# A change to a kernel

A Trainium2 kernel in raw Bass. Each change is traced through the code before it is run; then its result is given, and at the end why.

## The inputs

From the reference program:

~~~python
kernel_name = 'mk_decoder_postln_d1_seqx_r4_70ca60'
~~~

The reference program's inputs, by name, type and shape:

~~~text
x: float32 [64, 256, 256]
ctx_1024: float32 [64, 77, 256]
L0_attn_Wq: float32 [256, 256]
L0_attn_bq: float32 [256]
L0_attn_Wk: float32 [256, 256]
L0_attn_bk: float32 [256]
L0_attn_Wv: float32 [256, 256]
L0_attn_bv: float32 [256]
L0_attn_Wp: float32 [256, 256]
L0_attn_bp: float32 [256]
L0_ffn_weight: float32 [256, 256]
~~~

## The kernel

This version passes the check below. Parts that the changes do not touch are left out, as marked.

~~~python
from contextlib import ExitStack
import concourse.bass as bass
from concourse import mybir
F32 = mybir.dt.float32
F32R = mybir.dt.float32r
BF16 = mybir.dt.bfloat16
ALU = mybir.AluOpType
ACT = mybir.ActivationFunctionType
AX = mybir.AxisListType
P = 128
HEADS = 16
DH = 16
QUADS = 4
PB = 2
SLOTS = 24
HW = 32
NPARTS = 6
KROWS = NPARTS * DH
LEAD = 9.5
EPS = 1e-5
LEVELS = 5
MASK_LOW, MASK_HIGH = 1, 26
KEY_EXP = [i * (MASK_HIGH - MASK_LOW) - 50 for i in range(LEVELS)]
QUERY_EXP = [MASK_HIGH - KEY_EXP[0]] + [MASK_LOW - e for e in KEY_EXP[:-1]]
def decoder_layer(nc, x, ctx_in, wq, bq, wk, bk, wv, bv, wp, bp, wf, out):
    B, S, E = x.shape
    C = ctx_in.shape[1]
    NP = B // PB
    T = S // P
    KT = PB * T
    EC = E // P
    TOK = PB * S
    CP = 80
    XBUF = 3
    SCALE = float(DH) ** -0.5
# ... lines 36 to 39 left out
    with ExitStack() as ctx:
        def sb(name, shape, dt=F32):
            return ctx.enter_context(nc.sbuf_tensor(name, shape, dt))
        def bank(name):
            return ctx.enter_context(nc.psum_tensor(name, [P, 512], F32))
        class Signal:
            def __init__(self, name, per, step=1):
                self.sem = ctx.enter_context(nc.semaphore(name))
                self.per, self.step = per, step
            def value(self, pair, k):
                return pair * (self.per * self.step) + k * self.step
        def need(eng, signal, pair, k):
            v = signal.value(pair, k)
            if isinstance(v, int) and v <= 0:
                return
            eng.wait_ge(signal.sem, v)
        def need_apart(eng, signal, pair, k):
            v = signal.value(pair, k)
            if isinstance(v, int):
                return need(eng, signal, pair, k)
            v = eng.to_reg(v)
            eng.wait_ge(cst, CONSTANTS)
            eng.wait_ge(signal.sem, v)
        ps_av, ps_head = bank("ps_av"), bank("ps_head")
        ps_tail, ps_max, ps_st = ([bank(f"{n}{i}") for i in range(2)] for n in ("ps_tail", "ps_max", "ps_st"))
        ident = sb("ident", [P, P])
# ... lines 66 to 68 left out
        xmask = sb("xmask", [P, KT, C])
# ... lines 70 to 96 left out
        ctxT = sb("ctxT", [P, PB * EC, CP])
        BLOCKS = TOK // HW
# ... lines 99 to 108 left out
        h1T = sb("h1T", [P, EC, TOK])
        sc = sb("sc", [P, KT, C])
        nmx = sb("nmx", [P, KT])
        p2 = sb("p2", [P, KT, C])
        ssum = sb("ssum", [P, KT])
        rsum = sb("rsum", [P, KT])
        p2T = sb("p2T", [C, TOK])
# ... lines 116 to 122 left out
        WQK_IN, BQK_IN, W_IN = 16 * 2, 16 * 2, 16 * 12
# ... lines 124 to 134 left out
        mm_h1T, mm_sc, mm_pT = Signal("mm_h1T", 2), Signal("mm_sc", 1), Signal("mm_pT", 1)
# ... lines 136 to 138 left out
        ynT_hi_ok, h1T_ok = Signal("ynT_hi_ok", 2), Signal("h1T_ok", 2)
        p2_ok, p2T_ok, h2T_hi_ok = Signal("p2_ok", 1), Signal("p2T_ok", 1), Signal("h2T_hi_ok", 2)
# ... lines 141 to 145 left out
        mv_ok, var_ok, rstd_ok, shift_ok = ([Signal(f"{n}{i}", 1) for i in range(3)]
                                            for n in ("mv_ok", "var_ok", "rstd_ok", "shift_ok"))
        sc_ok, nmx_ok, rsum_ok = Signal("sc_ok", 1), Signal("nmx_ok", 1), Signal("rsum_ok", 1)
        h2T_lo_ok = Signal("h2T_lo_ok", 2)
        neghi_ok, negmax_ok = Signal("neghi_ok", 4), Signal("negmax_ok", 4)
        div_ok, ynT_lo_ok = Signal("div_ok", 4), Signal("ynT_lo_ok", 2)
        sel_ok, low_ok, xres_ok = Signal("sel_ok", SLOTS), Signal("low_ok", 4), Signal("xres_ok", 1)
        cst = ctx.enter_context(nc.semaphore("cst"))
        CONSTANTS = 12 + 2 * LEVELS + KT
        mask_in = ctx.enter_context(nc.semaphore("mask_in"))
        vcst = ctx.enter_context(nc.semaphore("vcst"))
        prep_mm = ctx.enter_context(nc.semaphore("prep_mm"))
        prep_hi = ctx.enter_context(nc.semaphore("prep_hi"))
        prep_lo = ctx.enter_context(nc.semaphore("prep_lo"))
        wp_ok = ctx.enter_context(nc.semaphore("wp_ok"))
        block = ctx.enter_context(nc.Block())
        def run(eng, iteration):
            iteration(-1, load=True, head=True)
            iteration(0, load=True, head=True, main=True)
            iteration(1, load=True, head=True, main=True, tail=True)
            iteration(2, load=True, head=True, main=True, tail=True, late=True)
            for p in range(3, NP - 2):
                iteration(p, load=True, head=True, main=True, tail=True, late=True)
            iteration(NP - 2, head=True, main=True, tail=True, late=True)
            iteration(NP - 1, main=True, tail=True, late=True)
            iteration(NP, tail=True, late=True)
            iteration(NP + 1, late=True)
        STEPS = [s / 4 for s in range(4 * SLOTS)]
        MAIN_SLOTS = STEPS[::4]
        def max_unit(p, t, main, head):
            if (t + LEAD) % 1:
                return None
            n = int(t + LEAD)
            if n < SLOTS:
                return (p, n) if main else None
            return (p + 1, n - SLOTS) if head else None
        MT_SLOT = {21.5: 0, 27.5: 1, 33.75: 2, 38.25: 3}
        MT_READ_SLOT = {21.25: 0, 26.75: 1, 33.75: 2, 38.25: 3}
        MROW_SLOT = {20.5: 0, 23.25: 1, 37.25: 2, 43: 3}
        AV_SLOT = {4.5: (0, 0), 7.75: (0, 1), 13: (1, 0), 13.25: (1, 1), 18.75: (2, 0), 19.5: (2, 1),
                   22.75: (3, 0), 24.25: (3, 1)}
        Y_SLOT = {7.75: 0, 14.25: 1, 19.75: 2, 24.25: 3}
        DIV_SLOT = {14: 0, 17: 1, 20.75: 2, 24: 3}
        YNT_SLOT = {20.75: 0, 26: 1}
        YNT_HI_SLOT = {22.25: 0, 29.25: 1}
        YNT_LO_SLOT = {26.25: 0, 29: 1}
        STACK_SLOT = {13.25: (0, 0), 17: (0, 1), 17.25: (1, 1), 19.5: (1, 0), 20: (2, 0), 20.75: (2, 1),
                      21.75: (3, 0), 31: (3, 1)}
        X_SLOT = {14: 0}
        RES_SLOT = {6: 0}
        BIAS_SLOT = {3.5: 0}
        XT_SLOT = {4.25: 0, 5.5: 1}
        XT_HI_SLOT = {3.5: 0, 5.25: 1}
        XT_LO_SLOT = {4.5: 0, 5.5: 1}
        QK_SLOT = {8.25: (0, 0), 10: (0, 1), 11.25: (1, 0), 14: (1, 1)}
        QK_HI_SLOT = {8.5: (0, 0), 10.5: (0, 1), 11.5: (1, 0), 14: (1, 1)}
        QK_REST_SLOT = {7.75: (0, 0), 10.25: (0, 1), 12.25: (1, 0), 15.5: (1, 1)}
        QK_MID_SLOT = {9.5: (0, 0), 10.75: (0, 1), 15.5: (1, 0), 20: (1, 1)}
        QK_COPY_SLOT = {9: (0, 0), 10: (0, 1), 15: (1, 0), 20.25: (1, 1)}
        QK_LOW_SLOT = {9.75: (0, 0), 10: (0, 1), 17: (1, 0), 20.75: (1, 1)}
        V_SLOT = {23.25: 0, 25.5: 1}
        V_READ_SLOT = {23.75: 0, 26.25: 1}
        PROJ_SLOT = {9.25: 0, 10.25: 1}
        PROJ_READ_SLOT = {9.25: 0, 10.25: 1}
        CTXT_SLOT = {10.75: 0}
        CTXT_READ_SLOT = {10.75: 0}
        STATS_SLOT = {10: (0, 0), 10.75: (0, 1), 22: (1, 0), 22.25: (1, 1), 32.75: (2, 0), 35.25: (2, 1)}
        AGGR_SLOT = {10.75: 0, 22.25: 1, 38.25: 2}
        POW_SLOT = {11.25: 0, 23.75: 1, 40.5: 2}
        NORM_SLOT = {13: (0, 0), 13.5: (0, 1), 25: (1, 0), 25.25: (1, 1), 45.5: (2, 0), 47.5: (2, 1)}
        H1T_SLOT = {14: 0, 14.25: 1}
        H1T_READ_SLOT = {14.25: 0, 14.75: 1}
        SCORE_SLOT = {16.75: 0}
        SCORE_MAX_SLOT = {16.75: 0}
        SOFTMAX_SLOT = {17.5: 0}
        PT_SLOT = {19.75: 0}
        PT_READ_SLOT = {19.75: 0}
        RSUM_SLOT = {19.25: 0}
        XAV_SLOT = {21: 0, 21.5: 1}
        XAV_READ_SLOT = {21.25: 0, 21.5: 1}
        H2T_SLOT = {27: 0, 27.25: 1}
        H2T_HI_SLOT = {26.5: 0, 28.5: 1}
        H2T_LO_SLOT = {28.25: 0, 28.5: 1}
        FFN_SLOT = {28.5: 0, 29.5: 1}
        FFN_READ_SLOT = {29.25: 0, 30: 1}
        STORE_SLOT = {45.25: 0, 46.75: 1}
        def heads_at(p, t, main, head):
            return [(p, t + SLOTS)] * main + [(p + 1, t)] * head
        def attention_at(p, t, tail, main):
            return [(p - 1, t + SLOTS)] * tail + [(p, t)] * main
        def tails_at(p, t, tail, late):
            return [(p - 2, t + SLOTS)] * late + [(p - 1, t)] * tail
        HI, HI_COPIES = (0, 2), (slice(1, 3), slice(3, 5))
        MID, MIDS, LOW = (3, 0), (slice(3, 6, 2), slice(0, 6, 5)), (4, 1)
        @block.sync
        def _(sp):
            sp.dma_start(xt[:, 0, :, :], x_tiles[:, 0:KT, :]).then_inc(x_in[0].sem, 16)
            for i, w in enumerate((wq, wk)):
                sp.dma_start(w_raw[:, i], w.rearrange("(c p) e -> p c e", p=P)).then_inc(wqk_in.sem, 16)
            with nc.allow_non_contiguous_dma(reason="biases by partition"):
                for i, b in enumerate((bq, bk)):
                    sp.dma_start(bqk[:, i, :], b.rearrange("(c p) -> p c", p=P)).then_inc(bqk_in.sem, 16)
                for i, w in enumerate((wv, wp, wf)):
                    sp.dma_start(w_raw[:, 2 + i], w.rearrange("(c p) e -> p c e", p=P)).then_inc(w_in.sem, 16)
                bv_rows = bv.rearrange("(c r j d) -> r j d c", r=2, j=4, d=DH)
                for j in range(4):
                    for r in range(2):
                        at = HW * j + DH * r
                        sp.dma_start(bv_col[at:at + DH, :], bv_rows[r, j]).then_inc(w_in.sem, 16)
            sp.dma_start(bp_row[:, :], bp.rearrange("(a e) -> a e", a=1)).then_inc(w_in.sem, 16)
            sp.wait_ge(cst, CONSTANTS)
            for i, first in enumerate((KROWS + 2, KROWS)):
                sp.dma_start(stack[i][first:P, :, :].rearrange("p h (t c) -> p (h t) c", c=P),
                             mask_rows[i][first:P, :].unsqueeze(1).to_broadcast([P - first, HEADS * KT, P]))\
                    .then_inc(mask_in, 16)
            def row_of_maxima(q, pair):
                need_apart(sp, mT_ok, pair, q + 1)
                sp.dma_start(stack[0][KROWS:KROWS + 2, 4 * q:4 * q + 4, :], negmax_t[:, :])\
                    .then_inc(mrow_in[q].sem, 16)
# ... lines 265 to 277 left out
            def iteration(p, load=False, head=False, main=False, tail=False, late=False):
                for t in STEPS:
                    if t in X_SLOT and load:
                        need_apart(sp, z_ok[0], p + 2 - XBUF, 2)
                        sp.dma_start(xt[:, (p + 2) % XBUF, :, :], x_tiles[:, bass.ds((p + 2) * KT, KT), :])\
# ... lines 283 to 288 left out
                    for pair, a in heads_at(p, t, main, head):
                        if a in MROW_SLOT and not (pair == 0 and MROW_SLOT[a] == 0):
                            row_of_maxima(MROW_SLOT[a], pair)
                        if a in STACK_SLOT:
                            if pair == 0 and STACK_SLOT[a] == (2, 1):
                                row_of_maxima(0, 0)
                            copy_stack(*STACK_SLOT[a], pair)
# ... lines 296 to 302 left out
            for b in range(PB):
                sp.wait_ge(out_done[b].sem, 16 * NP)
        @block.gpsimd
        def _(pool):
            pool.memset(ident[:, :], 0.0).then_inc(cst, 1)
            pool.memset(ident_b[:, :], 0.0).then_inc(cst, 1)
            pool.memset(xmask[:, :, :], 0.0).then_inc(cst, 1)
            pool.memset(neg_half[:, :], -0.5).then_inc(cst, 1)
            pool.memset(ones[:, :], 1.0).then_inc(cst, 1)
# ... lines 312 to 315 left out
            pool.wait_ge(cst, 9)
            for m in (ident, ident_b):
                pool.affine_select(out=m[:, :], in_=m[:, :], compare_op=ALU.not_equal, fill=1.0, base=0,
                                   pattern=[[-1, P]], channel_multiplier=1).then_inc(cst, 1)
            mq, mk = (m[KROWS:P, :] for m in mask_rows)
# ... lines 321 to 343 left out
            def iteration(p, load=False, head=False, main=False, tail=False, late=False):
                for t in STEPS:
# ... lines 346 to 356 left out
                    if unit and unit[1] % 6 == 5:
# ... lines 358 to 364 left out
                        pool.tensor_tensor(out=hi, in0=mx, in1=zeros[:, :].rearrange("p (k j) -> p k j", j=4),
                                           op=ALU.add).then_inc(neghi_ok.sem, 1)
                        need(pool, neghi_ok, pair, q + 1)
                        pool.tensor_tensor(out=lo, in0=mx, in1=hi, op=ALU.subtract).then_inc(negmax_ok.sem, 1)
# ... lines 369 to 394 left out
                    for pair, a in tails_at(p, t, tail, late):
                        if a in BIAS_SLOT:
                            need(pool, mm_xT, pair, 2)
                            if isinstance(pair, int) and pair == 0:
                                pool.wait_ge(prep_lo, 5)
                            xb = xt[:, pair % XBUF, :, :]
                            pool.tensor_tensor(out=xb, in0=xb, in1=bias_bc[:, :].unsqueeze(1).to_broadcast([P, KT, E]),
                                               op=ALU.add).then_inc(xres_ok.sem, 1)
                        if a in POW_SLOT:
                            ln = POW_SLOT[a]
                            n = PB if pair == NP - 1 else 1
                            for b in range(n):
                                tiles = slice(KT // n * b, KT // n * (b + 1))
                                need(pool, var_ok[ln], pair, b + 1)
                                pool.tensor_tensor(out=rstd[:, ln, tiles], in0=vareps[:, ln, tiles],
                                                   in1=neg_half[:, tiles], op=ALU.pow).then_inc(rstd_ok[ln].sem, 1)
                                need(pool, rstd_ok[ln], pair, b + 1)
                                pool.tensor_tensor(out=shift[:, ln, tiles], in0=negmean[:, ln, tiles],
                                                   in1=rstd[:, ln, tiles], op=ALU.mult).then_inc(shift_ok[ln].sem, 1)
            run(pool, iteration)
        @block.scalar
        def _(act):
            def weight_high(i):
                act.wait_ge(prep_mm, i + 1 + (i >= 2))
                dst = wfT if i == 4 else wT_hi[i]
                act.activation(dst[:, :, :].rearrange("p c e -> p (c e)"), ps_tail[i % 2][:, :],
                               ACT.Copy).then_inc(prep_hi, 1)
            def normalize(pair, ln, b):
                z = ln_tiles[ln]
                need(act, shift_ok[ln], pair, b + 1 if pair == NP - 1 else 1)
                for k in (T * b, T * b + 1):
                    last = act.activation(z[:, k, :], z[:, k, :], ACT.Identity, bias=shift[:, ln, k:k + 1],
                                          scale=rstd[:, ln, k:k + 1])
                last.then_inc(norm_ok[ln].sem, 1)
            def by_chunk(tile, b):
                return tile[:, :, b * S:(b + 1) * S]
            def banked(b):
                return ps_tail[b][:, :].rearrange("p (c s) -> p c s", s=S)
            def after_attention(pair, a):
                if a in NORM_SLOT:
                    normalize(pair, *NORM_SLOT[a])
                if a in CTXT_READ_SLOT:
                    need(act, mm_ctxT, pair, 1)
                    act.activation(ctxT[:, :, 0:C],
                                   ps_tail[0][:, 0:PB * EC * CP].rearrange("p (n c) -> p n c", c=CP)[:, :, 0:C],
                                   ACT.Copy).then_inc(ctxT_ok.sem, 1)
                if a in H1T_READ_SLOT:
                    b = H1T_READ_SLOT[a]
                    need(act, mm_h1T, pair, b + 1)
                    act.activation(by_chunk(h1T, b), banked(b), ACT.Copy).then_inc(h1T_ok.sem, 1)
                if a in SOFTMAX_SLOT:
                    need(act, nmx_ok, pair, 1)
                    need(act, rsum_ok, pair - 1, 1)
                    for k in range(KT):
                        last = act.activation(p2[:, k, :], sc[:, k, :], ACT.Exp, bias=nmx[:, k:k + 1],
                                              accum_out=ssum[:, k:k + 1])
                    last.then_inc(p2_ok.sem, 1)
                if a in PT_READ_SLOT:
                    need(act, mm_pT, pair, 1)
                    act.activation(p2T[:, :], ps_tail[1][0:C, :], ACT.Copy).then_inc(p2T_ok.sem, 1)
                if a in H2T_HI_SLOT:
                    b = H2T_HI_SLOT[a]
                    need(act, mm_h2T, pair, b + 1)
                    act.activation(by_chunk(h2T_hi, b), banked(b), ACT.Copy).then_inc(h2T_hi_ok.sem, 1)
            def prepare(pair, a):
                if a in MT_READ_SLOT:
                    q = MT_READ_SLOT[a]
                    need(act, mm_mT, pair, q + 1)
                    need(act, mrow_in[(q - 1) % 4], pair - (q == 0), 1)
                    act.activation(negmax_t[:, :], ps_av[:, :].bitcast(BF16)[0:2 * 4 * KT, 0:P], ACT.Copy)\
                        .then_inc(mT_ok.sem, 1)
                if a in QK_MID_SLOT:
                    c, i = QK_MID_SLOT[a]
                    need(act, rest_ok, pair, 2 * c + i + 1)
                    act.activation(parts[i][:, c, MIDS[i], :], rest[:, i:i + 1, :].to_broadcast([P, 2, TOK]),
                                   ACT.Copy).then_inc(mid_ok.sem, 1)
                    if pair == 0 and (c, i) != (0, 0):
                        weight_high(2 * c + i + 1)
                if a in XT_HI_SLOT:
                    c = XT_HI_SLOT[a]
                    need(act, mm_xT, pair, c + 1)
                    act.activation(xT_hi[:, c, :], ps_head[:, :], ACT.Copy).then_inc(xT_hi_ok.sem, 1)
                    if pair == 0:
                        weight_high(c)
                if a in QK_HI_SLOT:
                    c, i = QK_HI_SLOT[a]
                    need(act, mm_qk, pair, 2 * c + i + 1)
                    if pair == 0 and (c, i) == (0, 0):
                        act.wait_ge(bqk_in.sem, BQK_IN)
                    for q in (2 * c, 2 * c + 1):
                        need(act, stack_in[q][i], pair - 1, stack_in[q][i].per)
                    act.activation(parts[i][:, c, HI[i], :], ps_head[:, :], ACT.Identity,
                                   bias=bqk[:, i, c:c + 1]).then_inc(qk_hi_ok.sem, 1)
                if a in V_READ_SLOT:
                    b = V_READ_SLOT[a]
                    need(act, mm_v, pair, b + 1)
                    need(act, mm_av, pair - 1, 7 + b)
                    act.activation(v_ext[:, T * b:T * b + T, :, 0:DH].rearrange("p t h d -> p (t h) d"),
                                   ps_head[:, :].rearrange("p (n d) -> p n d", d=DH),
                                   ACT.Copy).then_inc(v_ok.sem, 1)
            def iteration(p, load=False, head=False, main=False, tail=False, late=False):
                for t in STEPS:
                    if main and t in MAIN_SLOTS:
                        s = int(t)
                        q = s // 6
                        need(act, mm_st, p, s + 1)
                        need(act, mm_av, p, 2 * q - 2)
                        act.activation(probs[:, q % 2, s % 6, :], ps_st[s % 2][:, :], ACT.Exp,
                                       scale=SCALE).then_inc(exp_ok.sem, 1)
                    for pair, a in attention_at(p, t, tail, main):
                        if a in YNT_HI_SLOT:
                            c = YNT_HI_SLOT[a]
                            need(act, ynT_ok, pair, c + 1)
                            need(act, mm_proj, pair - 1, 2)
                            act.activation(ynT_hi[:, c, :], ynT[:, c, :], ACT.Copy).then_inc(ynT_hi_ok.sem, 1)
                    for pair, a in heads_at(p, t, main, head):
                        prepare(pair, a)
# ... lines 512 to 515 left out
        def _(dve):
            steps = [0]
            def step(ins):
                steps[0] += 1
                ins.then_inc(vcst, 1)
                dve.wait_ge(vcst, steps[0])
# ... lines 522 to 526 left out
            def weight_low(i):
                dve.wait_ge(prep_hi, i + 1)
                dve.tensor_tensor(out=wT_lo[i][:, :, :].rearrange("p c e -> p (c e)"), in0=ps_tail[i % 2][:, :],
                                  in1=wT_hi[i][:, :, :].rearrange("p c e -> p (c e)").bitcast(F32),
                                  op=ALU.subtract).then_inc(prep_lo, 1)
            def ternary_weights():
                dve.wait_ge(w_in.sem, W_IN)
                step(dve.tensor_reduce(wf_abs[:, :], w_raw[:, 4], axis=AX.XY, op=ALU.add,
                                       apply_absolute_value=True))
                dve.wait_ge(prep_mm, 3)
                step(dve.tensor_scalar(fscale[:, :], ps_av[:, 0:1], 1.0 / (E * E), EPS, ALU.mult, ALU.max))
                for i, half in enumerate((0.5, -0.5)):
                    step(dve.tensor_scalar(wf_half[:, i:i + 1], fscale[:, :], half, None, ALU.mult))
# ... lines 540 to 544 left out
            def by_chunk(tile, b):
                return tile[:, :, b * S:(b + 1) * S]
            def banked(b):
                return ps_tail[b][:, :].rearrange("p (c s) -> p c s", s=S)
            def aggregate(pair, ln, tiles, b):
                need_apart(dve, stats_ok[ln], pair, b + 1)
                for k in range(KT)[tiles]:
                    last = dve.bn_aggr(mv[:, ln, k, :], bnst[:, ln, k, :])
                last.then_inc(mv_ok[ln].sem, 1)
                need(dve, mv_ok[ln], pair, b + 1 if pair == NP - 1 else 1)
                dve.tensor_scalar(vareps[:, ln, tiles], mv[:, ln, tiles, 1], EPS, None, ALU.add)
                dve.tensor_scalar(negmean[:, ln, tiles], mv[:, ln, tiles, 0], -1.0, None, ALU.mult)\
                    .then_inc(var_ok[ln].sem, 1)
            def after_attention(pair, a):
                if a in H2T_LO_SLOT:
                    b = H2T_LO_SLOT[a]
                    need(dve, h2T_hi_ok, pair, b + 1)
                    dve.tensor_tensor(out=by_chunk(h2T_lo, b), in0=banked(b), in1=by_chunk(h2T_hi, b).bitcast(F32),
                                      op=ALU.subtract).then_inc(h2T_lo_ok.sem, 1)
                if a in FFN_READ_SLOT:
                    b = FFN_READ_SLOT[a]
                    need(dve, mm_ffn, pair, b + 1)
                    need(dve, out_done[b], pair - 1, 1)
                    for k in (T * b, T * b + 1):
                        last = dve.scalar_tensor_tensor(
                            out=o_sb[:, k, :], in0=ps_tail[b][:, (k % T) * E:(k % T + 1) * E],
                            scalar=fscale[:, 0:1], in1=h2[:, k, :], op0=ALU.mult, op1=ALU.add)
                    last.then_inc(z_ok[2].sem, 1)
                if a in PROJ_READ_SLOT:
                    b = PROJ_READ_SLOT[a]
                    need(dve, mm_proj, pair, b + 1)
                    need(dve, xres_ok, pair, 1)
                    dve.tensor_tensor(out=h1[:, T * b:T * b + T, :].rearrange("p t e -> p (t e)"),
                                      in0=ps_tail[b][:, :],
                                      in1=xt[:, pair % XBUF, T * b:T * b + T, :].rearrange("p t e -> p (t e)"),
                                      op=ALU.add).then_inc(z_ok[0].sem, 1)
                if a in SCORE_MAX_SLOT:
                    need(dve, mm_sc, pair, 1)
                    dve.tensor_tensor(out=sc[:, :, :],
                                      in0=ps_tail[0][:, 0:KT * CP].rearrange("p (k c) -> p k c", c=CP)[:, :, 0:C],
                                      in1=xmask[:, :, :], op=ALU.add).then_inc(sc_ok.sem, 1)
                    need(dve, sc_ok, pair, 1)
                    dve.tensor_reduce(nmx[:, :], sc[:, :, :], axis=AX.X, op=ALU.max, negate=True)\
                        .then_inc(nmx_ok.sem, 1)
                if a in RSUM_SLOT:
                    need(dve, p2_ok, pair, 1)
                    dve.reciprocal(rsum[:, :], ssum[:, :]).then_inc(rsum_ok.sem, 1)
                if a in XAV_READ_SLOT:
                    b = XAV_READ_SLOT[a]
                    need(dve, rsum_ok, pair, 1)
                    need(dve, mm_xav, pair, b + 1)
                    for k in (T * b, T * b + 1):
                        last = dve.scalar_tensor_tensor(
                            out=h2[:, k, :], in0=ps_tail[b][:, (k % T) * E:(k % T + 1) * E],
                            scalar=rsum[:, k:k + 1], in1=h1[:, k, :], op0=ALU.mult, op1=ALU.add)
                    last.then_inc(z_ok[1].sem, 1)
                if a in STATS_SLOT:
                    ln, b = STATS_SLOT[a]
                    need(dve, z_ok[ln], pair, 1 + b)
                    for k in (T * b, T * b + 1):
                        last = dve.bn_stats(bnst[:, ln, k, :], ln_tiles[ln][:, k, :])
                    last.then_inc(stats_ok[ln].sem, 1)
                    if pair == NP - 1:
                        aggregate(pair, ln, slice(T * b, T * b + T), b)
                if a in AGGR_SLOT:
                    ln = AGGR_SLOT[a]
                    if pair != NP - 1:
                        aggregate(pair, ln, slice(0, KT), 1)
            def prepare(pair, a):
                if a in XT_LO_SLOT:
                    c = XT_LO_SLOT[a]
                    need(dve, xT_hi_ok, pair, c + 1)
                    dve.tensor_tensor(out=xT_lo[:, c, :], in0=ps_head[:, :], in1=xT_hi[:, c, :].bitcast(F32),
# ... lines 618 to 620 left out
                if a in QK_REST_SLOT:
# ... lines 622 to 625 left out
                    dve.scalar_tensor_tensor(out=rest[:, i, :], in0=ps_head[:, :], scalar=bqk[:, i, c:c + 1],
                                             in1=parts[i][:, c, HI[i], :], op0=ALU.add, op1=ALU.subtract)\
                        .then_inc(rest_ok.sem, 1)
                    if pair == 0:
# ... lines 630 to 633 left out
            def iteration(p, load=False, head=False, main=False, tail=False, late=False):
                for t in STEPS:
                    unit = max_unit(p, t, main, head)
                    if unit:
# ... lines 638 to 642 left out
                        m = rowmax[:, q % 2, b]
                        out, cols = (m[:, 0, :], P) if u == 0 else (m[:, 1, 2 * u - 2:2 * u], S)
                        dve.tensor_reduce(out, ps_max[n % 2][:, :].rearrange("p (j c) -> p j c", c=cols),
                                          axis=AX.X, op=ALU.max, negate=True).then_inc(max_ok.sem, 1)
                    for pair, a in attention_at(p, t, tail, main):
                        if a in Y_SLOT:
# ... lines 649 to 651 left out
                            dve.transpose(y_raw[:, q % 2].rearrange("p k r -> p (k r)"), ps_av[:, :])\
                                .then_inc(y_ok.sem, 1)
                            if pair == 0 and q == 0:
                                dve.wait_ge(prep_mm, 7)
                                dve.tensor_copy(bias_bc[:, :], ps_tail[1][:, 0:E]).then_inc(prep_lo, 1)
                            need(dve, y_ok, pair, q + 1)
                            dve.reciprocal(rden[:, q % 2, :], y_raw[:, q % 2, :, DH]).then_inc(rden_ok.sem, 1)
# ... lines 659 to 670 left out
        def _(pe):
            def three_passes(dst, st_hi, st_lo, mv_hi, mv_lo, chunks):
                n = 0
                for c in range(chunks):
                    for a, m in ((st_hi, mv_hi), (st_hi, mv_lo), (st_lo, mv_hi)):
                        last = pe.matmul(dst, a(c), m(c), start=(n == 0), stop=(n == 3 * chunks - 1))
                        n += 1
                return last
            pe.wait_ge(cst, 11)
            def transpose_weights(i, src):
                for ci in range(EC):
                    for co in range(EC):
                        last = pe.transpose(ps_tail[i % 2][:, ci * E + co * P:ci * E + co * P + P],
                                            src[:, co, ci * P:(ci + 1) * P], ident[:, :])
                last.then_inc(prep_mm, 1)
            def fill(n):
                for _ in range(n):
                    pe.transpose(ps_max[0][:, 0:P], ident[:, :], ident[:, :])
            def first_xT(c):
                if c == 0:
                    pe.wait_ge(wqk_in.sem, WQK_IN)
                    transpose_weights(0, w_raw[:, 0])
                    transpose_weights(1, w_raw[:, 1])
                else:
                    fill(5)
            def first_qk(n):
                if n == 1:
                    fill(6)
                elif n == 2:
                    pe.wait_ge(vcst, 4)
                    pe.matmul(ps_av[:, 0:1], ones[:, :], wf_abs[:, :], start=True, stop=True).then_inc(prep_mm, 1)
                    pe.wait_ge(w_in.sem, W_IN)
                    pe.wait_ge(prep_lo, 1)
# ... lines 704 to 712 left out
            def bias_row():
                pe.wait_ge(prep_lo, 4)
                n = 0
                for c in range(EC):
                    for part in (wT_hi[3], wT_lo[3]):
                        pe.matmul(ps_tail[1][:, 0:E], bv_bc[:, c, :], part[:, c, :].bitcast(F32),
                                  start=(n == 0), stop=False)
                        n += 1
                pe.matmul(ps_tail[1][:, 0:E], ones[0:1, :], bp_row[:, :], start=False, stop=True).then_inc(prep_mm, 1)
            def after_attention(pair, a):
                if a in H2T_SLOT:
                    b = H2T_SLOT[a]
                    if pair == NP - 1:
                        fill(16 if b == 0 else 6)
                    need(pe, norm_ok[1], pair, b + 1)
                    transpose_batch(h2, b).then_inc(mm_h2T.sem, 1)
                if a in FFN_SLOT:
                    b = FFN_SLOT[a]
                    if pair == NP - 1:
                        fill(3)
                    need(pe, h2T_lo_ok, pair, b + 1)
                    for t in range(T):
                        tok = slice((T * b + t) * P, (T * b + t + 1) * P)
                        n = 0
                        for c in range(EC):
                            for part in (h2T_hi, h2T_lo):
                                last = pe.matmul(ps_tail[b][:, t * E:(t + 1) * E], part[:, c, tok], wfT[:, c, :],
                                                 start=(n == 0), stop=(n == 2 * EC - 1))
                                n += 1
                    last.then_inc(mm_ffn.sem, 1)
                if a in PROJ_SLOT:
                    b = PROJ_SLOT[a]
                    if pair == 0 and b == 0:
                        pe.wait_ge(prep_hi, 5)
                        pe.wait_ge(prep_lo, 5)
                    need(pe, ynT_lo_ok, pair, 2)
                    need(pe, z_ok[2], pair - 1, b + 1)
                    for t in range(T):
                        tok = slice((T * b + t) * P, (T * b + t + 1) * P)
                        last = three_passes(ps_tail[b][:, t * E:(t + 1) * E],
                                            lambda c: ynT_hi[:, c, tok], lambda c: ynT_lo[:, c, tok],
                                            lambda c: wT_hi[3][:, c, :], lambda c: wT_lo[3][:, c, :], EC)
                    last.then_inc(mm_proj.sem, 1)
                if a in CTXT_SLOT:
                    need(pe, ctx_landed, pair, 1)
                    need(pe, z_ok[0], pair, 1)
                    for b in range(PB):
                        for c in range(EC):
                            n = b * EC + c
                            last = pe.transpose(ps_tail[0][:, n * CP:n * CP + C],
                                                ctx_sb[:, b, c * P:(c + 1) * P], ident[0:C, 0:C])
                    last.then_inc(mm_ctxT.sem, 1)
                if a in H1T_SLOT:
                    b = H1T_SLOT[a]
                    if pair == NP - 1:
                        fill(10 if b == 0 else 3)
                    need(pe, norm_ok[0], pair, b + 1)
                    if b == 0:
                        need(pe, ctxT_ok, pair, 1)
                    transpose_batch(h1, b).then_inc(mm_h1T.sem, 1)
                if a in SCORE_SLOT:
                    if pair == NP - 1:
                        fill(3)
                    need(pe, h1T_ok, pair, 2)
                    for k in range(KT):
                        for c in range(EC):
                            last = pe.matmul(ps_tail[0][:, k * CP:k * CP + C], h1T[:, c, k * P:(k + 1) * P],
                                             ctxT[:, (k // T) * EC + c, 0:C], start=(c == 0), stop=(c == EC - 1))
                    last.then_inc(mm_sc.sem, 1)
                if a in PT_SLOT:
                    if pair == NP - 1:
                        fill(8)
                    need(pe, p2_ok, pair, 1)
                    for k in range(KT):
                        last = pe.transpose(ps_tail[1][0:C, k * P:(k + 1) * P], p2[:, k, :], ident[:, :])
                    last.then_inc(mm_pT.sem, 1)
                if a in XAV_SLOT:
                    b = XAV_SLOT[a]
                    if pair == NP - 1:
                        fill(3)
                    need(pe, p2T_ok, pair, 1)
                    for t in range(T):
                        k = T * b + t
                        last = pe.matmul(ps_tail[b][:, t * E:(t + 1) * E], p2T[:, k * P:(k + 1) * P],
                                         ctx_sb[:, b, :], start=True, stop=True)
                    last.then_inc(mm_xav.sem, 1)
            def transpose_batch(src, b):
                for c in range(EC):
                    for t in range(T):
                        last = pe.transpose(ps_tail[b][:, (c * T + t) * P:(c * T + t + 1) * P],
                                            src[:, T * b + t, c * P:(c + 1) * P], ident[:, :])
                return last
            def attend(pair, q, b):
                need(pe, sel_ok, pair, 6 * q + 3 * b + 3)
                if q == 0:
                    need(pe, v_ok, pair, b + 1)
                if b == 0:
                    need(pe, y_ok, pair, q)
                    if q < 3 or not (isinstance(pair, int) and pair == NP - 1):
                        need(pe, mT_ok, pair, q + 2)
                for kb in range(T):
                    for j in range(4):
                        if kb == 0:
                            pr = probs[:, q % 2, 3 * b + j // 2, S * (j % 2):S * (j % 2) + S]
                        else:
                            pr = probs[:, q % 2, 3 * b + 2, P * j:P * j + P]
                        last = pe.matmul(ps_av[HW * j:HW * j + HW, b * S + kb * P:b * S + S],
                                         v_ext[:, T * b + kb, 4 * q + j, :], pr,
                                         start=(kb == 0), stop=(kb == 1), skip_group_check=True,
                                         tile_position=(0, HW * j))
                last.then_inc(mm_av.sem, 1)
                if pair == 0 and (q, b) == (0, 1):
                    bias_row()
            def prepare(pair, a):
# ... lines 827 to 832 left out
                if a in XT_SLOT:
                    c = XT_SLOT[a]
                    if pair == 0 and c == 0:
                        fill(7)
                    if c == 0:
                        need(pe, x_in[pair % XBUF], pair // XBUF, 1)
                        need(pe, v_ok, pair - 1, 2)
                    else:
                        need(pe, xT_lo_ok, pair, 1)
                    for k in range(KT):
                        last = pe.transpose(ps_head[:, k * P:(k + 1) * P], xt[:, pair % XBUF, k, c * P:(c + 1) * P], ident[:, :])
                    last.then_inc(mm_xT.sem, 1)
                    if pair == 0:
                        first_xT(c)
                if a in QK_SLOT:
                    c, i = QK_SLOT[a]
                    n = 2 * c + i + 1
                    if pair == 0 and n <= 2:
                        pe.wait_ge(prep_lo, n)
                    if n == 1:
                        need(pe, xT_lo_ok, pair, 2)
                    else:
                        need(pe, rest_ok, pair, n - 1)
                    out_c = slice(c * P, (c + 1) * P)
                    three_passes(ps_head[:, :],
                                 lambda k: wT_hi[i][:, k, out_c], lambda k: wT_lo[i][:, k, out_c],
# ... lines 859 to 861 left out
                if a in V_SLOT:
                    b = V_SLOT[a]
                    if b == 0:
                        need(pe, rest_ok, pair, 4)
                    else:
                        need(pe, v_ok, pair, 1)
                    for tile in range(T):
                        tok = slice((T * b + tile) * P, (T * b + tile + 1) * P)
                        last = three_passes(ps_head[:, tile * E:(tile + 1) * E],
                                            lambda c: xT_hi[:, c, tok], lambda c: xT_lo[:, c, tok],
                                            lambda c: wT_hi[2][:, c, :], lambda c: wT_lo[2][:, c, :], EC)
                    last.then_inc(mm_v.sem, 1)
            def iteration(p, load=False, head=False, main=False, tail=False, late=False):
                for t in STEPS:
                    if main and t in MAIN_SLOTS:
                        s = int(t)
                        q, b, u = s // 6, s // 3 % 2, s % 3
# ... lines 879 to 881 left out
                        t0 = b * S
                        for j in (range(4) if u == 2 else range(2 * u, 2 * u + 2)):
                            h = 4 * q + j
                            if u == 2:
                                keys, queries, at = slice(t0 + P, t0 + S), slice(t0 + P, t0 + S), P * j
                            else:
                                keys, queries, at = slice(t0, t0 + P), slice(t0, t0 + S), S * (j % 2)
# ... lines 889 to 922 left out
_INS = ["x", "ctx_1024", "L0_attn_Wq", "L0_attn_bq", "L0_attn_Wk", "L0_attn_bk", "L0_attn_Wv", "L0_attn_bv",
        "L0_attn_Wp", "L0_attn_bp", "L0_ffn_weight"]
def kernel(**inputs):
# ... lines 926 to 931 left out
    for name in _INS:
        a = _np.ascontiguousarray(inputs[name])
        arrays[f"in_{name}"] = a
        args.append(nc.dram_tensor(f"in_{name}", a.shape, _mybir.dt.from_np(a.dtype), kind="ExternalInput").ap())
    shape = inputs["x"].shape
    args.append(nc.dram_tensor("out_0", shape, _mybir.dt.float32, kind="ExternalOutput").ap())
# ... lines 938 to 941 left out
~~~

## The check

Each version is built for the chip and then run in the instruction-level simulator with its race detector on. The run must end, and the outputs must be finite and agree with the reference within bounds. A version can fail by a data race, a semaphore race, a deadlock, NaN or inf, wrong values, a read of memory that it has not written, or a refusal by the build. The simulator fills memory that was never written with NaN and refuses most reads of bytes that still belong to an earlier tile.

## Change 1, to the kernel above

~~~diff
--- before.py
+++ after.py
@@ -229,6 +229,8 @@
         FFN_SLOT = {28.5: 0, 29.5: 1}
         FFN_READ_SLOT = {29.25: 0, 30: 1}
         STORE_SLOT = {45.25: 0, 46.75: 1}
+        def halves(pair):
+            return [(0, (0, 1)), (1, (2, 3))] if pair == NP - 1 else [(0, (0, 1, 2, 3))]
         def heads_at(p, t, main, head):
             return [(p, t + SLOTS)] * main + [(p + 1, t)] * head
         def attention_at(p, t, tail, main):
@@ -443,15 +445,18 @@
                     need(act, mm_h1T, pair, b + 1)
                     act.activation(by_chunk(h1T, b), banked(b), ACT.Copy).then_inc(h1T_ok.sem, 1)
                 if a in SOFTMAX_SLOT:
-                    need(act, nmx_ok, pair, 1)
                     need(act, rsum_ok, pair - 1, 1)
-                    for k in range(KT):
-                        last = act.activation(p2[:, k, :], sc[:, k, :], ACT.Exp, bias=nmx[:, k:k + 1],
-                                              accum_out=ssum[:, k:k + 1])
-                    last.then_inc(p2_ok.sem, 1)
+                    for b, tiles in halves(pair):
+                        need(act, nmx_ok, pair, b + 1)
+                        for k in tiles:
+                            last = act.activation(p2[:, k, :], sc[:, k, :], ACT.Exp, bias=nmx[:, k:k + 1],
+                                                  accum_out=ssum[:, k:k + 1])
+                        last.then_inc(p2_ok.sem, 1)
                 if a in PT_READ_SLOT:
-                    need(act, mm_pT, pair, 1)
-                    act.activation(p2T[:, :], ps_tail[1][0:C, :], ACT.Copy).then_inc(p2T_ok.sem, 1)
+                    for b, tiles in halves(pair):
+                        need(act, mm_pT, pair, b + 1)
+                        cols = slice(P * tiles[0], P * tiles[-1] + P)
+                        act.activation(p2T[:, cols], ps_tail[1][0:C, cols], ACT.Copy).then_inc(p2T_ok.sem, 1)
                 if a in H2T_HI_SLOT:
                     b = H2T_HI_SLOT[a]
                     need(act, mm_h2T, pair, b + 1)
@@ -579,15 +584,17 @@
                                       in1=xt[:, pair % XBUF, T * b:T * b + T, :].rearrange("p t e -> p (t e)"),
                                       op=ALU.add).then_inc(z_ok[0].sem, 1)
                 if a in SCORE_MAX_SLOT:
-                    need(dve, mm_sc, pair, 1)
-                    dve.tensor_tensor(out=sc[:, :, :],
-                                      in0=ps_tail[0][:, 0:KT * CP].rearrange("p (k c) -> p k c", c=CP)[:, :, 0:C],
-                                      in1=xmask[:, :, :], op=ALU.add).then_inc(sc_ok.sem, 1)
-                    need(dve, sc_ok, pair, 1)
-                    dve.tensor_reduce(nmx[:, :], sc[:, :, :], axis=AX.X, op=ALU.max, negate=True)\
-                        .then_inc(nmx_ok.sem, 1)
+                    for b, tiles in halves(pair):
+                        k = slice(tiles[0], tiles[-1] + 1)
+                        need(dve, mm_sc, pair, b + 1)
+                        dve.tensor_tensor(out=sc[:, k, :],
+                                          in0=ps_tail[0][:, 0:KT * CP].rearrange("p (k c) -> p k c", c=CP)[:, k, 0:C],
+                                          in1=xmask[:, k, :], op=ALU.add).then_inc(sc_ok.sem, 1)
+                        need(dve, sc_ok, pair, b + 1)
+                        dve.tensor_reduce(nmx[:, k], sc[:, k, :], axis=AX.X, op=ALU.max, negate=True)\
+                            .then_inc(nmx_ok.sem, 1)
                 if a in RSUM_SLOT:
-                    need(dve, p2_ok, pair, 1)
+                    need(dve, p2_ok, pair, len(halves(pair)))
                     dve.reciprocal(rsum[:, :], ssum[:, :]).then_inc(rsum_ok.sem, 1)
                 if a in XAV_READ_SLOT:
                     b = XAV_READ_SLOT[a]
@@ -770,32 +777,35 @@
                     if b == 0:
                         need(pe, ctxT_ok, pair, 1)
                     transpose_batch(h1, b).then_inc(mm_h1T.sem, 1)
-                if a in SCORE_SLOT:
                     if pair == NP - 1:
-                        fill(3)
-                    need(pe, h1T_ok, pair, 2)
-                    for k in range(KT):
-                        for c in range(EC):
-                            last = pe.matmul(ps_tail[0][:, k * CP:k * CP + C], h1T[:, c, k * P:(k + 1) * P],
-                                             ctxT[:, (k // T) * EC + c, 0:C], start=(c == 0), stop=(c == EC - 1))
-                    last.then_inc(mm_sc.sem, 1)
+                        scores(pair, b, (T * b, T * b + 1))
+                if a in SCORE_SLOT and pair < NP - 1:
+                    scores(pair, 1, range(KT))
                 if a in PT_SLOT:
-                    if pair == NP - 1:
-                        fill(8)
-                    need(pe, p2_ok, pair, 1)
-                    for k in range(KT):
-                        last = pe.transpose(ps_tail[1][0:C, k * P:(k + 1) * P], p2[:, k, :], ident[:, :])
-                    last.then_inc(mm_pT.sem, 1)
+                    for b, tiles in halves(pair):
+                        if pair == NP - 1:
+                            fill(3)
+                        need(pe, p2_ok, pair, b + 1)
+                        for k in tiles:
+                            last = pe.transpose(ps_tail[1][0:C, k * P:(k + 1) * P], p2[:, k, :], ident[:, :])
+                        last.then_inc(mm_pT.sem, 1)
                 if a in XAV_SLOT:
                     b = XAV_SLOT[a]
                     if pair == NP - 1:
                         fill(3)
-                    need(pe, p2T_ok, pair, 1)
+                    need(pe, p2T_ok, pair, b + 1 if pair == NP - 1 else 1)
                     for t in range(T):
                         k = T * b + t
                         last = pe.matmul(ps_tail[b][:, t * E:(t + 1) * E], p2T[:, k * P:(k + 1) * P],
                                          ctx_sb[:, b, :], start=True, stop=True)
                     last.then_inc(mm_xav.sem, 1)
+            def scores(pair, b, tiles):
+                need(pe, h1T_ok, pair, b + 1)
+                for k in tiles:
+                    for c in range(EC):
+                        last = pe.matmul(ps_tail[0][:, k * CP:k * CP + C], h1T[:, c, k * P:(k + 1) * P],
+                                         ctxT[:, (k // T) * EC + c, 0:C], start=(c == 0), stop=(c == EC - 1))
+                last.then_inc(mm_sc.sem, 1)
             def transpose_batch(src, b):
                 for c in range(EC):
                     for t in range(T):
~~~

### Trace

1. The diff in order.
 - `halves(pair)` is new: two groups, tiles (0,1) and (2,3), for pair NP-1, and one group of four otherwise.
 - ACT softmax: the `nmx_ok` wait moves inside the group loop. It touches `p2`, `sc`, `nmx`, `ssum` and `p2_ok`.
 - ACT `PT_READ_SLOT`: `ps_tail[1][0:C, cols]` goes to `p2T[:, cols]` per group, with `mm_pT` and `p2T_ok`.
 - DVE `SCORE_MAX_SLOT`: per group it reads `ps_tail[0]` and writes `sc` and `nmx`, with `mm_sc`, `sc_ok` and `nmx_ok`.
 - DVE `RSUM_SLOT`: the `p2_ok` target becomes the number of groups.
 - PE: `scores` is issued inside `H1T_SLOT` for pair NP-1 and stays at `SCORE_SLOT` for the others. `PT_SLOT` is split into groups, and `XAV_SLOT` waits `p2T_ok` at b+1 for pair NP-1 and still at 1 for the others.

2. Pairs below NP-1. `run` passes ints from Python `range`, so `pair < NP - 1` and `pair == NP - 1` are ordinary tests. `halves` returns `(0, (0,1,2,3))`, so the waits are at k=1, `cols` is 0:512 and the slices are 0:4. `scores(pair, 1, range(KT))` waits `h1T_ok` at 2, as before, and increments `mm_sc` once. These pairs keep their instructions; only the two softmax waits swap order. `rsum_ok` of the previous pair does not depend on the current `nmx_ok` wait, so the swap is harmless.

3. Semaphore counts in the last pair. Signals `mm_sc`, `sc_ok`, `nmx_ok`, `p2_ok`, `mm_pT` and `p2T_ok` have per=1. Pair NP-1 waits NP-1+1 = NP, then NP+1. Each signal gets NP-1 increments from earlier pairs and two from this one. No later pair uses them. Each has one incrementing engine, so no wait can be met by another source. `RSUM_SLOT` waits `p2_ok` at NP+1, after all four `ssum` columns exist.

4. Could the early scores hang? PE at slot 14 transposes h1 half 0, increments `mm_h1T`, then `scores` waits `h1T_ok` at 1. ACT reaches that read at 14.25, after both normalisations at 13 and 13.5. Those wait on `shift_ok`, which comes from pool and DVE statistics of h1, none of which needs scores. PE then transposes half 1, and ACT reads it at 14.75. DVE waits for `mm_sc` only at 16.75. The chain moves forward with no cycle.

5. Does scores(0) overwrite live data? `transpose_batch(h1, 0)` fills `ps_tail[0]` columns 0:512, and ACT reads them before `h1T_ok` 1. `scores` waits for that and writes columns 0:80 and 80:160 (the first C of each). `ctxT` was waited for by `ctxT_ok` at b == 0. The moving operand for k=0,1 is chunk 0,1 of `ctxT`, which is batch 0. The data are right.

6. scores(1) writes `ps_tail[0]` from columns 160 and 240, after waiting `h1T_ok` at 2. Meanwhile DVE, released by `mm_sc` 1, runs `dve.tensor_tensor(out=sc[:, k, :], in0=ps_tail[0]...[:, k, 0:C]` for k 0:2, in columns 0:160. Is there a wait by PE on that DVE read? The waits on the path are `norm_ok[0]` at 2 and `h1T_ok` at 2, both produced by ACT work that does not wait for `sc_ok` or `nmx_ok`. DVE's half 0 does not wait for `mm_sc` 2 either. The bytes are disjoint, but `ps_tail[0]` is one [P, 512] fp32 tensor, one 2 KiB bank, on all four quadrants. The Trainium skill's page on PSUM says TensorE and VectorE on the same bank and quadrant at once is a collision, disjoint columns included, and guards must be by bank × quadrant. Before the change the single `mm_sc` followed all scores, so this pair did not exist. The transposes and the ACT copy may separate the two in time, but nothing orders them.

7. The `PT` split has the same shape in `ps_tail[1]`. PE transposes k=0,1 into columns 0:256 after `p2_ok` 1 and increments `mm_pT`. It then runs `fill(3)` into `ps_max[0]`, waits `p2_ok` 2 and transposes k=2,3 into columns 256:512. ACT issues all four Exp, then waits `mm_pT` 1 and reads `ps_tail[1][0:C, 0:256]`. Does anything separate the read from the second transposes? PE's wait is met by the last Exp, which precedes the copy on ACT. The copy's wait is met by the first transposes. While ACT evaluates k=2,3, PE has time to finish k=0,1. The last Exp then releases the second transposes just when ACT is free to start the copy. The overlap is therefore likely in time, not just permitted. The partitions 0:C are the same on both sides, so the quadrants coincide.

8. Other reuse. XAV b=0 writes `ps_tail[0]` after `p2T_ok` 1. Does that cover DVE's read of score half 1? ACT issues the p2T copy only after its queue has passed the wait on `nmx_ok` 2, which follows `sc_ok` 2. So the read is finished. XAV b=1 writes `ps_tail[1]` after `p2T_ok` 2, when both copies are complete. XAV b=0 reads `p2T` columns 0:256, exactly the first copy.

9. Accumulation flags. Scores half 1 begins with `start=(c == 0)`, clearing the bank's bits but not its data; half 0 is already complete, so its values stay. The PT transposes do not accumulate. The operands are narrower versions of legal ones.

10. The hidden parts (`kernel`, the ends of `iteration`) are not needed: the relevant waits in steps 6 and 7 are printed. Byte contents are ordered throughout. The faults are two unordered pairs in shared banks: PE against DVE in `ps_tail[0]` (6), met first in program order, and PE against ACT in `ps_tail[1]` (7), nearly forced to overlap. Values, counts and progress hold, so the forecast is a race reported as a PSUM bank conflict. The remaining doubt is whether the detector treats disjoint columns of one bank as a conflict.

Verdict before the run: it fails with a data race (chance of passing: 14 in 100).

### Result

The version failed with a data race.

~~~text
PsumBankConflict: PSUM bank conflict (core 0): PE WRITE(ps_tail0) and the earlier DVE READ(ps_tail0) both use PSUM bank 2, partitions 0-31, and nothing orders them: the earlier instruction is DVE instruction #2707 and engine PE is only synchronized with DVE instructions through #2698.
Prior Instruction I-16686 : DVE TensorTensor wait:S[mm_sc]>=32 out=[dt.float32@sc_set:[[308, 128], [1, 154]]] in=[dt.float32@ps_tail0_set:[[512, 128], [80, 2], [1, 77]], dt.float32@xmask_set:[[308, 128], [1, 154]]] op=AluOpType.add  update:S[sc_ok]++1
Current Instruction I-31886 :  PE Matmult wait:S[h1T_ok]>=64 out=[dt.float32@ps_tail0_set+160:[[512, 128], [1, 77]]] in=[dt.float32@ctxT_set+160:[[320, 128], [1, 77]], dt.float32@h1T_set+256:[[1024, 128], [1, 128]]] start_tensor_calc=True stop_tensor_calc=False tile_size=(128, 128) tile_position=(0, 0) 
~~~

## Trying a fix

Step 6 found this: PE's I-31886 writes `ps_tail0` at +160 after `h1T_ok` 64, unordered with DVE's I-16686, released by `mm_sc` 32. PE needs `sc_ok` 32 first. Step 7's twin in `ps_tail[1]` needs `p2T_ok` 32.

~~~diff
--- before.py
+++ after.py
@@ -779,4 +779,5 @@
                     transpose_batch(h1, b).then_inc(mm_h1T.sem, 1)
                     if pair == NP - 1:
+                        need(pe, sc_ok, pair, b)
                         scores(pair, b, (T * b, T * b + 1))
                 if a in SCORE_SLOT and pair < NP - 1:
@@ -786,4 +787,5 @@
                         if pair == NP - 1:
                             fill(3)
+                            need(pe, p2T_ok, pair, b)
                         need(pe, p2_ok, pair, b + 1)
                         for k in tiles:
~~~

In the last pair, half 1 now follows the read of half 0 in both banks; at b = 0 the waits ask only for the previous pair's counts. DVE and ACT reach those reads on half 0 alone, so no printed cycle forms, and no count changes. The main risks are a deadlock through a left-out line and a further bank conflict hidden behind the first. Chance of passing: 88 in 100.

The patched version passed the check.

The pass shows that with both new waits in place the reported conflict is gone and no deadlock arises; the version was not run on a chip. The patch cures the fault, but gives up the overlap of PE's half 1 with the half 0 reads. The second wait was not tested alone. The forecast's "DVE and ACT reach those reads on half 0 alone" is false for ACT: all four Exp, with `nmx_ok` at NP+1, come first. PE's half 1 scores precede that, so no cycle forms.

## Why change 1 failed

The rule is that of the checker and of the Trainium skill's page on PSUM: two engines on one bank and quadrant must be ordered, disjoint columns included. Before the change one `mm_sc` followed all the score matmuls and one `mm_pT` all the transposes, so each reader met a finished bank. A chip would be harmed whenever the two accesses overlap in time: the page reports `PSUM_COLLISION` and mostly wrong data in colliding reads.

The trace in hindsight. Step 6 decided it, and the result settles the doubt of step 10: disjoint columns of one bank do count as a conflict. Step 7's pair is unordered in the printed code, but no run reported it, since the first conflict ended the run. Its claim of likely overlap rests on a guess about timing. The patched version orders both pairs. The left-out lines were not needed to find the fault.

To carry over. When one batch of PSUM writes with a single completion increment is split into groups with earlier increments, check that each later group's write is ordered against the reader of the earlier group, before it or after it, wherever the two share a bank and quadrant, whatever their columns. Groups in different banks or quadrants do not need this order.
